# A change to a kernel

A Trainium2 kernel in raw Bass. Each change is traced through the code before it is run; then its result is given, and at the end why.

## The inputs

From the reference program:

~~~python
kernel_name = 'mk_decoder_preln_d2_seqx_r8_70d41b'
~~~

The reference program's inputs, by name, type and shape:

~~~text
x: float32 [64, 128, 128]
ctx_1024: float32 [64, 77, 128]
mask_BxS2_ik0: int32 [64, 77]
L0_attn_w_qkv: float32 [384, 128]
L0_attn_b_qkv: float32 [384]
L0_attn_w_out: float32 [128, 128]
L0_attn_b_out: float32 [128]
L0_xattn_ln_g: float32 [128]
L0_xattn_ln_b: float32 [128]
L0_xattn_Wq: float32 [128, 1024]
L0_xattn_Wkv: float32 [128, 2048]
L0_xattn_Wm: float32 [128, 1024]
L0_xattn_Wo: float32 [1024, 128]
L0_xattn_bo: float32 [128]
L0_ffn_router_w: float32 [8, 128]
L0_ffn_w1: float32 [8, 128, 512]
L0_ffn_b1: float32 [8, 512]
L0_ffn_w2: float32 [8, 512, 128]
L0_ffn_b2: float32 [8, 128]
L1_attn_W1: float32 [128, 512]
L1_attn_b1: float32 [512]
L1_attn_W2: float32 [128, 128]
L1_attn_b2: float32 [128]
L1_attn_gamma: float32 [128]
L1_attn_beta: float32 [128]
L1_xattn_Wq: float32 [128, 128]
L1_xattn_bq: float32 [128]
L1_xattn_Wk: float32 [128, 128]
L1_xattn_bk: float32 [128]
L1_xattn_Wv: float32 [128, 128]
L1_xattn_bv: float32 [128]
L1_xattn_Wo: float32 [128, 128]
L1_xattn_bo: float32 [128]
L1_ffn_w_gate: float32 [352, 128]
L1_ffn_w_up: float32 [352, 128]
L1_ffn_w_down: float32 [128, 352]
~~~

## The kernel

This version passes the check below. Parts that the changes do not touch are left out, as marked.

~~~python
from contextlib import ExitStack
import numpy as np
import concourse.bass as bass
from concourse import mybir
F32 = mybir.dt.float32
BF16 = mybir.dt.bfloat16
I32 = mybir.dt.int32
U32 = mybir.dt.uint32
ALU = mybir.AluOpType
ACT = mybir.ActivationFunctionType
AX = mybir.AxisListType
B, S, D = 64, 128, 128
H, DH = 16, 8
# ... lines 14 to 19 left out
GI = 352
# ... lines 21 to 23 left out
def due(value):
    return not isinstance(value, int) or value > 0
def inside(b):
    return not isinstance(b, int) or 0 <= b < B
# ... lines 28 to 36 left out
    def sbuf(self, name, shape, dt=F32):
        return self.ctx.enter_context(self.nc.sbuf_tensor(f"{self.stage}_{name}", list(shape), dt))
# ... lines 39 to 43 left out
def over_sequences(eng, step, n=B, head=2, tail=2):
    for b in range(head):
        step(b, b % 2, False)
    with eng.Fori(head // 2, (n - tail) // 2) as j:
        for r in range(2):
            step(2 * j + r, r, False)
    for b in range(n - tail, n):
        step(b, b % 2, b == n - 1)
# ... lines 52 to 61 left out
class NormBuffers:
    def __init__(self, mem, name="ln"):
# ... lines 64 to 67 left out
        self.xn = mem.sbuf(f"{name}_xn", [128, 2, D])
# ... lines 69 to 72 left out
        self.xn_done = mem.sem(f"{name}_xn_done")
def norm_statistics(dve, ln, x, b, p):
    if due(b - 1):
        dve.wait_ge(ln.xn_done, b - 1)
    dve.bn_stats(ln.stats[:, p], x).then_inc(ln.stats_done, 1)
    dve.wait_ge(ln.stats_done, b + 1)
def norm_moments(dve, ln, p):
    dve.bn_aggr(ln.mv[:, p], ln.stats[:, p]).then_inc(ln.moments_done, 1)
def norm_rsqrt(pool, ln, consts, b, p):
    pool.wait_ge(ln.moments_done, b + 1)
    pool.tensor_tensor(ln.var_eps[:, p:p + 1], ln.mv[:, p, 1:2], consts.eps[:, 0:1], ALU.add)\
        .then_inc(ln.eps_added, 1)
    pool.wait_ge(ln.eps_added, b + 1)
    pool.tensor_tensor(ln.rstd[:, p:p + 1], ln.var_eps[:, p:p + 1], consts.minus_half[:, 0:1], ALU.pow)\
        .then_inc(ln.rstd_done, 1)
def norm_apply(dve, ln, x, b, p):
    dve.wait_ge(ln.rstd_done, b + 1)
    dve.tensor_scalar(ln.xn[:, p], x, ln.mv[:, p, 0:1], ln.rstd[:, p:p + 1], ALU.subtract, ALU.mult)\
        .then_inc(ln.xn_done, 1)
def stage_causal_attention(nc, X, w, consts):
    with ExitStack() as ctx:
        mem = Memory(nc, ctx, "a")
# ... lines 95 to 125 left out
        xT_made, xT_copied = mem.sem("xT_made"), mem.sem("xT_copied")
# ... lines 127 to 134 left out
        ln = NormBuffers(mem, "ln")
        with nc.Block() as block:
            @block.tensor
            def _(pe):
                def transpose_x(b, p):
                    pe.wait_ge(ln.xn_done, b + 1)
                    if due(4 * b):
                        pe.wait_ge(turned, 4 * b)
                    pe.transpose(p_xT, ln.xn[:, p], consts.ident[:]).then_inc(xT_made, 1)
# ... lines 144 to 183 left out
                def project_out(b):
                    pe.wait_ge(oT_made, b + 1)
                    pe.wait_ge(vx_made, b + 3 if not isinstance(b, int) else min(b + 3, B))
                    pe.matmul(p_y, oT[:], woT[:], start=True, stop=True).then_inc(y_made, 1)
                def step(b, p, last):
                    first = isinstance(b, int) and b == 0
                    ahead = not isinstance(b, int) or b + 2 < B
# ... lines 191 to 219 left out
                over_sequences(pe, step, tail=4)
            @block.vector
            def _(dve):
                def rotate(b, p):
# ... lines 224 to 226 left out
                    for n in range(4):
                        dve.scalar_tensor_tensor(out=turn[:, n], in0=pf[:, 128 * n:128 * n + 128],
                                                 scalar=bias[:, n:n + 1], in1=rope[:, n], op0=ALU.add,
                                                 op1=ALU.mult).then_inc(turned, 1)
# ... lines 231 to 259 left out
                def attended(b, p):
# ... lines 261 to 267 left out
                    dve.tensor_tensor(oT[:], po[:, 0:128], rec[:], ALU.mult).then_inc(oT_made, 1)
                def residual(b):
                    dve.wait_ge(bo_added, b + 1)
                    dve.wait_ge(y_made, b + 1)
                    dve.tensor_tensor(X[:, b], p_y, X[:, b], ALU.add).then_inc(y_added, 1)
                def step(b, p, last):
                    first = isinstance(b, int) and b == 0
                    norm_next = not isinstance(b, int) or b + 3 < B
# ... lines 276 to 281 left out
                    if norm_next:
                        norm_statistics(dve, ln, X[:, b + 3], b + 3, 1 - p)
                    lowest(b, 3)
                    if norm_next:
                        norm_moments(dve, ln, 1 - p)
# ... lines 287 to 289 left out
                    if not first:
                        residual(b - 1)
                    if norm_next:
                        dve.wait_ge(xT_made, b + 2)
                        norm_apply(dve, ln, X[:, b + 3], b + 3, 1 - p)
                    if not last:
                        lowest(b + 1, 1)
                    if not isinstance(b, int) or b + 2 < B:
                        rotate(b + 2, p)
                    if last:
                        attended(b, p)
                        residual(b)
# ... lines 302 to 304 left out
                for b in (0, 1, 2):
                    norm_statistics(dve, ln, X[:, b], b, b % 2)
                    norm_moments(dve, ln, b % 2)
                    if due(b - 1):
                        dve.wait_ge(xT_made, b - 1)
                    norm_apply(dve, ln, X[:, b], b, b % 2)
# ... lines 311 to 315 left out
                over_sequences(dve, step, tail=4)
            @block.scalar
            def _(act):
                def copy_xT(b):
                    if due(b):
                        act.wait_ge(proj_made, b)
                    if due(b):
                        act.wait_ge(v_made, b)
                    act.wait_ge(xT_made, b + 1)
                    act.activation(xT[:], p_xT, ACT.Copy).then_inc(xT_copied, 1)
# ... lines 326 to 340 left out
                def step(b, p, last):
                    for u in range(NU):
# ... lines 343 to 348 left out
                        if u == 2 and (not isinstance(b, int) or b + 2 < B):
                            copy_xT(b + 2)
                copy_xT(0)
                copy_xT(1)
                exponentials(0, 0)
                over_sequences(act, step, tail=4)
            @block.gpsimd
            def _(pool):
                def spread_keys(b, p):
                    pool.wait_ge(roped, b + 1)
                    for u in range(NU):
                        if due(4 * b - 8 + u + 1):
                            pool.wait_ge(scored, 4 * b - 8 + u + 1)
                        pool.tensor_tensor(kx[:, p, u], qk[:, p, 1].unsqueeze(1).broadcast_to([128, NG, 128]),
                                           hsel[:, NG * u:NG * u + NG].unsqueeze(2).broadcast_to([128, NG, 128]),
                                           ALU.mult).then_inc(kx_made, 1)
                def add_bias(b):
                    pool.wait_ge(ln.xn_done, b + 1)
                    pool.tensor_tensor(X[:, b], X[:, b], bo[:], ALU.add).then_inc(bo_added, 1)
                def step(b, p, last):
                    add_bias(b)
                    if not isinstance(b, int) or b + 3 < B:
                        norm_rsqrt(pool, ln, consts, b + 3, 1 - p)
                    if not isinstance(b, int) or b + 2 < B:
                        spread_keys(b + 2, p)
                for b in (0, 1, 2):
                    norm_rsqrt(pool, ln, consts, b, b % 2)
                spread_keys(0, 0)
                spread_keys(1, 1)
                over_sequences(pool, step, tail=4)
def stage_memory_attention(nc, X, w, consts):
    NP = XH // 2
    KN = S + CK
    with ExitStack() as ctx:
        mem = Memory(nc, ctx, "b")
# ... lines 384 to 418 left out
        xT_made, xT_copied = mem.sem("xT_made"), mem.sem("xT_copied")
# ... lines 420 to 426 left out
        ln = NormBuffers(mem, "ln")
# ... lines 428 to 432 left out
        with nc.Block() as block:
            @block.sync
            def _(sp):
# ... lines 436 to 441 left out
                over_sequences(sp, step)
            @block.tensor
            def _(pe):
                def transpose_x(b, p):
                    pe.wait_ge(ln2.xn_done, b + 1)
                    if due(b - 2):
                        pe.wait_ge(y_added, b - 2)
                    pe.transpose(p_xT, ln2.xn[:, p], consts.ident[:]).then_inc(xT_made, 1)
# ... lines 450 to 508 left out
                def project_out(b):
# ... lines 510 to 512 left out
                    pe.wait_ge(xT_copied, b + 3 if not isinstance(b, int) else min(b + 3, B))
# ... lines 514 to 516 left out
                def step(b, p, last):
                    first = isinstance(b, int) and b == 0
# ... lines 519 to 544 left out
                over_sequences(pe, step)
            @block.vector
            def _(dve):
# ... lines 548 to 554 left out
                def divide(b, i):
# ... lines 556 to 563 left out
                    for h in range(2):
                        dve.tensor_scalar(pn[:, i % 2, h, 0:KN], pr[:, i % 2, h, 0:KN], rec[:, i % 2, h:h + 1],
                                          None, ALU.mult).then_inc(normed, 1)
# ... lines 567 to 573 left out
                def residual(b):
                    dve.wait_ge(y_made, b + 1)
                    dve.tensor_tensor(X[:, b], p_y, X[:, b], ALU.add).then_inc(y_added, 1)
                    dve.wait_ge(y_added, b + 1)
                    dve.tensor_tensor(X[:, b], X[:, b], bo[:], ALU.add).then_inc(x_written, 1)
                def step(b, p, last):
                    ahead = not isinstance(b, int) or b + 2 < B
                    for i in range(NP):
                        if ahead and i == 1:
                            norm_statistics(dve, ln, X[:, b + 2], b + 2, p)
                        if ahead and i == 4:
                            dve.wait_ge(ln2.xn_done, b + 1)
                            norm_apply(dve, ln, X[:, b + 2], b + 2, p)
                            dve.wait_ge(ln.xn_done, b + 3)
                            norm_statistics(dve, ln2, ln.xn[:, p], b + 2, p)
# ... lines 589 to 594 left out
                        if ahead and i == 1:
                            norm_moments(dve, ln, p)
                        if ahead and i == 4:
                            norm_moments(dve, ln2, p)
                        if ahead and i == 7:
                            dve.wait_ge(xT_made, b + 1)
                            norm_apply(dve, ln2, ln.xn[:, p], b + 2, p)
                        if i == 3 and not (isinstance(b, int) and b == 0):
                            residual(b - 1)
# ... lines 604 to 607 left out
                    if last:
                        residual(b)
# ... lines 610 to 612 left out
                for b in (0, 1):
                    norm_statistics(dve, ln, X[:, b], b, b)
                    norm_moments(dve, ln, b)
                    if due(b - 1):
                        dve.wait_ge(ln2.xn_done, b - 1)
                    norm_apply(dve, ln, X[:, b], b, b)
                    dve.wait_ge(ln.xn_done, b + 1)
                    norm_statistics(dve, ln2, ln.xn[:, b], b, b)
                    norm_moments(dve, ln2, b)
                    if due(b - 1):
                        dve.wait_ge(xT_made, b - 1)
                    norm_apply(dve, ln2, ln.xn[:, b], b, b)
# ... lines 625 to 627 left out
                over_sequences(dve, step)
            @block.scalar
            def _(act):
                def copy_xT(b):
                    if due(NC_ * b):
                        act.wait_ge(pj_made, NC_ * b)
                    act.wait_ge(xT_made, b + 1)
                    act.activation(xT[:], p_xT, ACT.Identity, bias=gain[:, 1:2], scale=gain[:, 0:1])\
                        .then_inc(xT_copied, 1)
# ... lines 637 to 683 left out
                def step(b, p, last):
                    for i in range(NP):
                        if i == 1 and not (isinstance(b, int) and b == 0):
# ... lines 687 to 695 left out
                        if i == 0 and not last:
                            copy_xT(b + 1)
# ... lines 698 to 703 left out
                copy_xT(0)
# ... lines 705 to 707 left out
                over_sequences(act, step)
            @block.gpsimd
            def _(pool):
                def step(b, p, last):
                    if not isinstance(b, int) or b + 2 < B:
                        norm_rsqrt(pool, ln, consts, b + 2, p)
                        norm_rsqrt(pool, ln2, consts, b + 2, p)
                for b in (0, 1):
                    norm_rsqrt(pool, ln, consts, b, b)
                    norm_rsqrt(pool, ln2, consts, b, b)
                over_sequences(pool, step)
def stage_route(nc, X, w, consts, routed):
    XN, gate, put_slot, get_slot, buf = routed
    EB = E * B
    with ExitStack() as ctx:
        mem = Memory(nc, ctx, "r")
# ... lines 724 to 747 left out
        xT_made, xT_copied = mem.sem("xT_made"), mem.sem("xT_copied")
# ... lines 749 to 753 left out
        ln = NormBuffers(mem, "ln")
        rows = buf.rearrange("(n p m) d -> n p (m d)", p=128, m=1024 // D)
        with nc.Block() as block:
# ... lines 757 to 762 left out
            def _(pe):
                def transpose_x(b, p):
                    if due(b - 1):
                        pe.wait_ge(xT_copied, b - 1)
                    pe.wait_ge(ln.xn_done, b + 1)
                    pe.transpose(pm[:, p, 0:128], ln.xn[:, p], consts.ident[:]).then_inc(xT_made, 1)
# ... lines 769 to 776 left out
                over_sequences(pe, step)
# ... lines 778 to 783 left out
            def _(act):
                def step(b, p, last):
                    if due(b):
                        act.wait_ge(logits_made, b)
                    act.wait_ge(xT_made, b + 1)
                    act.activation(xT[:], pm[:, p, 0:128], ACT.Copy).then_inc(xT_copied, 1)
                over_sequences(act, step)
# ... lines 791 to 793 left out
            def _(dve):
                def step(b, p, last):
                    ahead = not isinstance(b, int) or b + 2 < B
                    if ahead:
                        norm_statistics(dve, ln, X[:, b + 2], b + 2, p)
                    dve.wait_ge(logits_made, b + 1)
                    dve.tensor_scalar(logits[:, b], pl[:, 0:E], 0.0, None, ALU.add).then_inc(logits_copied, 1)
                    if ahead:
                        norm_moments(dve, ln, p)
                        dve.wait_ge(xT_made, b + 1)
                        dve.wait_ge(kept_xn, b + 1)
                        norm_apply(dve, ln, X[:, b + 2], b + 2, p)
                    if not last:
                        keep(b + 1, 1 - p)
                def keep(b, p):
                    dve.wait_ge(ln.xn_done, b + 1)
                    dve.tensor_scalar(XN[:, b], ln.xn[:, p], 1.0, None, ALU.mult).then_inc(kept_xn, 1)
                dve.memset(zeros[:], 0.0).then_inc(zeroed, 1)
                dve.memset(ones[:], 1.0).then_inc(zeroed, 1)
                for b in (0, 1):
                    norm_statistics(dve, ln, X[:, b], b, b)
                    norm_moments(dve, ln, b)
                    if due(b - 1):
                        dve.wait_ge(xT_made, b - 1)
                    if due(b - 1):
                        dve.wait_ge(kept_xn, b - 1)
                    norm_apply(dve, ln, X[:, b], b, b)
                keep(0, 0)
                over_sequences(dve, step)
# ... lines 823 to 836 left out
                chain(dve.tensor_tensor(hit[:], hit[:], per_expert(rank), ALU.mult))
                chain(dve.reciprocal(total[:], total[:]))
                chain(dve.tensor_tensor(total[:], total[:], top[:], ALU.mult))
# ... lines 840 to 854 left out
                chain(dve.tensor_tensor(place[:], place[:], one_hot[:], ALU.mult))
                chain(dve.tensor_reduce(pos[:], place[:], AX.X, ALU.add))
                chain(dve.tensor_tensor(hit[:], one_hot[:], per_expert(base), ALU.mult))
                chain(dve.tensor_reduce(start[:], hit[:], AX.X, ALU.add))
                chain(dve.tensor_scalar(kept[:], pos[:], CAP + 0.5, None, ALU.is_lt))
                chain(dve.tensor_tensor(gate[:], total[:], kept[:], ALU.mult))
                chain(dve.tensor_tensor(slot[:], start[:], pos[:], ALU.add))
                chain(dve.tensor_scalar(kept[:], kept[:], -float(1 << 20), float(1 << 20), ALU.mult, ALU.add))
# ... lines 863 to 868 left out
            def _(pool):
                for b in (0, 1):
                    norm_rsqrt(pool, ln, consts, b, b)
                def step(b, p, last):
                    if not isinstance(b, int) or b + 2 < B:
                        norm_rsqrt(pool, ln, consts, b + 2, p)
                over_sequences(pool, step)
# ... lines 876 to 882 left out
def stage_experts(nc, w, consts, buf, answers):
# ... lines 884 to 886 left out
    with ExitStack() as ctx:
        mem = Memory(nc, ctx, "e")
# ... lines 889 to 898 left out
        py = mem.psum("py", [128, 2, 512])
        w_loaded = [mem.sem("w_loaded0"), mem.sem("w_loaded1")]
        x_loaded = [mem.sem("x_loaded0"), mem.sem("x_loaded1")]
        xT_made, xT_copied = mem.sem("xT_made"), mem.sem("xT_copied")
        h_made, h_done = mem.sem("h_made"), mem.sem("h_done")
# ... lines 904 to 912 left out
        with nc.Block() as block:
            @block.sync
            def _(sp):
                def body(j):
                    for r in range(2):
# ... lines 918 to 927 left out
                        for g in range(G):
                            k = G * r + g
                            n = N * j + k
                            if due(n - 1):
                                sp.wait_ge(xT_made, n - 1)
                            sp.dma_start(xr[:, k % 2], x_rows[n]).then_inc(x_loaded[k % 2], 16)
                            if not (isinstance(j, int) and k == 0):
# ... lines 935 to 943 left out
            def _(pe):
                def transposes(j, k):
# ... lines 946 to 952 left out
                    last.then_inc(xT_made, 1)
                def up(j, k):
                    n = N * j + k
                    r = k // G
                    if k % G == 0:
                        if due(64 * (j + 1)):
                            pe.wait_ge(w_loaded[r], 64 * (j + 1))
                    pe.wait_ge(xT_copied, n + 1)
                    for f in range(NF):
                        if due(NF * (n - 1) + f + 1):
                            pe.wait_ge(h_done, NF * (n - 1) + f + 1)
                        pe.matmul(ph[:, f], w1[:, r, 128 * f:128 * f + 128], xT[:, k % 2], start=True, stop=True)\
                            .then_inc(h_made, 1)
                def down(j, k):
                    n = N * j + k
                    r = (k // G) % 2
                    if due(n - 1):
                        pe.wait_ge(y_done, n - 1)
                    pe.wait_ge(h_done, NF * n + NF)
                    for t in range(T):
                        for f in range(NF):
                            last = pe.matmul(py[:, k % 2, 128 * t:128 * t + 128], hT[:, k % 2, f, 128 * t:128 * t + 128],
                                             w2[:, r, f], start=f == 0, stop=f == NF - 1)
                    last.then_inc(y_made, 1)
                def body(j):
                    for k in range(N):
                        transposes(j, k)
                        up(j, k)
                        down(j, k)
                over_pairs(pe, body)
            @block.scalar
            def _(act):
                def body(j):
                    for k in range(N):
# ... lines 987 to 993 left out
                        for f in range(NF):
                            act.wait_ge(h_made, NF * n + f + 1)
                            act.activation(hT[:, k % 2, f], ph[:, f], ACT.Gelu, bias=b1[:, r, f:f + 1])\
                                .then_inc(h_done, 1)
                over_pairs(act, body)
            @block.vector
            def _(dve):
                def copy_xT(j, k):
                    if due(NF * (N * j + k - 1)):
                        dve.wait_ge(h_made, NF * (N * j + k - 1))
                    dve.wait_ge(xT_made, N * j + k + 1)
                    dve.tensor_copy(xT[:, k % 2], px[:, k % 2]).then_inc(xT_copied, 1)
                def body(j):
                    for k in range(N):
                        n = N * j + k
                        copy_xT(j, k)
# ... lines 1010 to 1016 left out
def stage_combine(nc, X, consts, gate, get_slot, answers):
    with ExitStack() as ctx:
        mem = Memory(nc, ctx, "c")
# ... lines 1020 to 1023 left out
        with nc.Block() as block:
# ... lines 1025 to 1034 left out
            def _(dve):
                for b in range(B):
                    dve.wait_ge(fetched[b % RING], 16 * (b // RING + 1))
                    dve.scalar_tensor_tensor(out=X[:, b], in0=y[:, b % RING], scalar=gate[:, b:b + 1],
                                             in1=X[:, b], op0=ALU.mult, op1=ALU.add).then_inc(added, 1)
def stage_moe(nc, X, w, consts):
    with ExitStack() as ctx:
        mem = Memory(nc, ctx, "m")
        gate = mem.sbuf("gate", [128, B])
# ... lines 1044 to 1046 left out
        with ExitStack() as ctx2:
            XN = Memory(nc, ctx2, "m").sbuf("XN", [128, B, D])
            stage_route(nc, X, w, consts, (XN, gate, put_slot, get_slot, buf))
        stage_experts(nc, w, consts, buf, answers)
        stage_combine(nc, X, consts, gate, get_slot, answers)
def stage_silu_attention(nc, X, w, consts):
    with ExitStack() as ctx:
        mem = Memory(nc, ctx, "d")
# ... lines 1055 to 1080 left out
        py = mem.psum("py", [128, 512])
# ... lines 1082 to 1084 left out
        xT_made, xT_copied = mem.sem("xT_made"), mem.sem("xT_copied")
# ... lines 1086 to 1093 left out
        ln = NormBuffers(mem, "ln")
        ln2 = NormBuffers(mem, "ln2")
        steps = dict(n=B + 2, head=4, tail=6)
        with nc.Block() as block:
            @block.tensor
            def _(pe):
                def transpose_x(b, p):
                    pe.wait_ge(ln.xn_done, b + 1)
                    if due(b):
                        pe.wait_ge(xT_copied, b)
                    pe.transpose(p_xT, ln.xn[:, p], consts.ident[:]).then_inc(xT_made, 1)
# ... lines 1105 to 1142 left out
                def transpose_n(b, p):
                    pe.wait_ge(ln2.xn_done, b + 1)
                    if due(b):
                        pe.wait_ge(y_added, b)
                    pe.transpose(p_nT, ln2.xn[:, p], consts.ident[:]).then_inc(nT_made, 1)
# ... lines 1148 to 1179 left out
                over_sequences(pe, step, **steps)
            @block.scalar
            def _(act):
                def copy_xT(b, p):
                    if due(b - 1):
                        act.wait_ge(uv_made, b - 1)
                    act.wait_ge(xT_made, b + 1)
                    act.activation(xT[:, p], p_xT, ACT.Copy).then_inc(xT_copied, 1)
                def activate_qk(b, p):
# ... lines 1189 to 1195 left out
                    for n in range(2):
                        act.activation(qk[:, p, n], pqk[:, 128 * n:128 * n + 128], ACT.Silu,
                                       bias=bias[:, n + 1:n + 2]).then_inc(qk_acted, 1)
                def activate_u(b, p):
# ... lines 1200 to 1202 left out
                    act.activation(uT[:, p], p_u, ACT.Silu, bias=bias[:, 0:1]).then_inc(u_acted, 1)
                def spread_values(b, p):
# ... lines 1205 to 1209 left out
                    for u in range(NU):
                        op = act.activation(o[:, u, u], i[:, u], ACT.Silu)
                    op.then_inc(vx_made, 1)
                def weigh(b, u):
# ... lines 1214 to 1217 left out
                    act.activation(at[:, u % 2].rearrange("p g q -> p (g q)"), sc[:, u % 2], ACT.Silu)\
# ... lines 1219 to 1225 left out
                def step(b, p, last):
                    for u in range(NU):
# ... lines 1228 to 1231 left out
                        if u == 0 and inside(b + 2):
                            copy_xT(b + 2, p)
# ... lines 1234 to 1242 left out
                for b in (0, 1):
                    copy_xT(b, b)
# ... lines 1245 to 1248 left out
                over_sequences(act, step, **steps)
            @block.vector
            def _(dve):
# ... lines 1252 to 1256 left out
                def spread_last(b, p):
# ... lines 1258 to 1260 left out
                    dve.tensor_tensor(qx[:, p, 3], qk[:, p, 0].unsqueeze(1).broadcast_to([128, NG, 128]),
                                      hsel[:, NG * 3:NG * 4].unsqueeze(2).broadcast_to([128, NG, 128]),
                                      ALU.mult).then_inc(qx3_made, 1)
                def gate_z(b, p):
# ... lines 1265 to 1268 left out
                    dve.scalar_tensor_tensor(out=zT[:], in0=po[:, 0:128], scalar=1.0 / S, in1=uT[:, p],
                                             op0=ALU.mult, op1=ALU.mult).then_inc(zT_made, 1)
                def copy_z(b, p):
                    if due(b - 1):
                        dve.wait_ge(ln2.xn_done, b - 1)
                    dve.wait_ge(z_back, b + 1)
                    dve.tensor_scalar(z[:, p], p_z, 1.0, None, ALU.mult).then_inc(z_copied, 1)
                def residual(b):
                    dve.wait_ge(b2_added, b + 1)
                    dve.wait_ge(y_made, b + 1)
                    dve.tensor_tensor(X[:, b], p_y, X[:, b], ALU.add).then_inc(y_added, 1)
                def step(b, p, last):
                    if inside(b - 2):
                        if due(b - 3):
                            dve.wait_ge(nT_made, b - 3)
                        norm_apply(dve, ln2, z[:, p], b - 2, p)
                    if inside(b - 1):
                        gate_z(b - 1, 1 - p)
                    if inside(b + 3):
                        norm_statistics(dve, ln, X[:, b + 3], b + 3, 1 - p)
                    if inside(b + 1):
                        spread_last(b + 1, 1 - p)
                    if inside(b + 3):
                        norm_moments(dve, ln, 1 - p)
                    if inside(b - 1):
                        copy_z(b - 1, 1 - p)
                        dve.wait_ge(z_copied, b)
                        norm_statistics(dve, ln2, z[:, 1 - p], b - 1, 1 - p)
                    if inside(b + 1):
                        bias_v(b + 1)
                    if inside(b - 1):
                        norm_moments(dve, ln2, 1 - p)
                    if inside(b + 3):
                        dve.wait_ge(xT_made, b + 2)
                        norm_apply(dve, ln, X[:, b + 3], b + 3, 1 - p)
                    if inside(b - 2):
                        residual(b - 2)
                dve.memset(vx[:], 0.0).then_inc(zeroed, 1)
                dve.wait_ge(zeroed, 1)
                for b in (0, 1, 2):
                    norm_statistics(dve, ln, X[:, b], b, b % 2)
                    norm_moments(dve, ln, b % 2)
                    if due(b - 1):
                        dve.wait_ge(xT_made, b - 1)
                    norm_apply(dve, ln, X[:, b], b, b % 2)
                bias_v(0)
                spread_last(0, 0)
                over_sequences(dve, step, **steps)
            @block.gpsimd
            def _(pool):
                def spread_queries(b, p, u):
# ... lines 1320 to 1322 left out
                    pool.tensor_tensor(qx[:, p, u], qk[:, p, 0].unsqueeze(1).broadcast_to([128, NG, 128]),
                                       hsel[:, NG * u:NG * u + NG].unsqueeze(2).broadcast_to([128, NG, 128]),
                                       ALU.mult).then_inc(qx_made, 1)
                def add_bias(b):
                    pool.wait_ge(ln.xn_done, b + 1)
                    pool.tensor_tensor(X[:, b], X[:, b], b2[:], ALU.add).then_inc(b2_added, 1)
                def step(b, p, last):
                    if inside(b):
                        add_bias(b)
                    if inside(b + 3):
                        norm_rsqrt(pool, ln, consts, b + 3, 1 - p)
                    if inside(b - 1):
                        norm_rsqrt(pool, ln2, consts, b - 1, 1 - p)
# ... lines 1336 to 1338 left out
                for b in (0, 1, 2):
                    norm_rsqrt(pool, ln, consts, b, b % 2)
# ... lines 1341 to 1343 left out
                over_sequences(pool, step, **steps)
def stage_context_attention(nc, X, w, consts):
    KP = 96
    with ExitStack() as ctx:
        mem = Memory(nc, ctx, "f")
# ... lines 1349 to 1383 left out
        xT_made, xT_copied = mem.sem("xT_made"), mem.sem("xT_copied")
# ... lines 1385 to 1392 left out
        ln = NormBuffers(mem, "ln")
        with nc.Block() as block:
            @block.sync
            def _(sp):
# ... lines 1397 to 1400 left out
                over_sequences(sp, step)
            @block.tensor
            def _(pe):
                def transpose_x(b, p):
                    pe.wait_ge(ln.xn_done, b + 1)
                    if due(2 * b):
                        pe.wait_ge(qk_made, 2 * b)
                    pe.transpose(p_xT, ln.xn[:, p], consts.ident[:]).then_inc(xT_made, 1)
# ... lines 1409 to 1450 left out
                def project_out(b):
                    pe.wait_ge(oT_made, b + 1)
                    pe.wait_ge(vx_made, b + 3 if not isinstance(b, int) else min(b + 3, B))
# ... lines 1454 to 1484 left out
                over_sequences(pe, step, tail=4)
            @block.vector
            def _(dve):
                def biases(b, p):
                    if due(4 * b - 4):
                        dve.wait_ge(scored, 4 * b - 4)
                    dve.tensor_scalar(neg[:, p], allowed[:, b], 0.5, -NEG, ALU.is_lt, ALU.mult).then_inc(neg_made, 1)
                    dve.wait_ge(proj_made, b + 1)
                    dve.tensor_scalar(qT[:, p], pf[:, 0:128], bias[:, 0:1], -DH ** -0.5, ALU.add, ALU.mult)\
# ... lines 1494 to 1519 left out
                def attended(b):
# ... lines 1521 to 1527 left out
                    dve.scalar_tensor_tensor(out=oT[:], in0=po[:, 0:128], scalar=valid[:, bass.ds(b, 1)],
                                             in1=rec[:], op0=ALU.mult, op1=ALU.mult).then_inc(oT_made, 1)
                def residual(b):
                    dve.wait_ge(bo_added, b + 1)
                    dve.wait_ge(y_made, b + 1)
                    dve.tensor_tensor(X[:, b], p_y, X[:, b], ALU.add).then_inc(y_added, 1)
                def step(b, p, last):
# ... lines 1535 to 1540 left out
                    if inside(b + 3):
                        norm_statistics(dve, ln, X[:, b + 3], b + 3, 1 - p)
                    lowest(b, 3)
                    if inside(b + 3):
                        norm_moments(dve, ln, 1 - p)
# ... lines 1546 to 1548 left out
                    if inside(b - 1):
                        residual(b - 1)
                    if inside(b + 3):
                        dve.wait_ge(xT_made, b + 2)
                        norm_apply(dve, ln, X[:, b + 3], b + 3, 1 - p)
# ... lines 1554 to 1557 left out
                    if last:
                        attended(b)
                        residual(b)
# ... lines 1561 to 1566 left out
                for b in (0, 1, 2):
                    norm_statistics(dve, ln, X[:, b], b, b % 2)
                    norm_moments(dve, ln, b % 2)
                    if due(b - 1):
                        dve.wait_ge(xT_made, b - 1)
                    norm_apply(dve, ln, X[:, b], b, b % 2)
# ... lines 1573 to 1577 left out
                over_sequences(dve, step, tail=4)
            @block.scalar
            def _(act):
                def copy_xT(b):
                    if due(b):
                        act.wait_ge(proj_made, b)
                    act.wait_ge(xT_made, b + 1)
                    act.activation(xT[:], p_xT, ACT.Copy).then_inc(xT_copied, 1)
# ... lines 1586 to 1600 left out
                def step(b, p, last):
                    for u in range(NU):
# ... lines 1603 to 1608 left out
                        if u == 2 and inside(b + 2):
                            copy_xT(b + 2)
                act.wait_ge(ready, 3)
                copy_xT(0)
                copy_xT(1)
                exponentials(0, 0)
                over_sequences(act, step, tail=4)
            @block.gpsimd
            def _(pool):
                def spread_keys(b, p):
                    pool.wait_ge(qk_made, 2 * b + 2)
                    for u in range(NU):
                        if due(4 * b - 8 + u + 1):
                            pool.wait_ge(scored, 4 * b - 8 + u + 1)
                        pool.tensor_tensor(kx[:, p, u], kT[:, p].unsqueeze(1).broadcast_to([128, NG, CK]),
                                           hsel[:, NG * u:NG * u + NG].unsqueeze(2).broadcast_to([128, NG, CK]),
                                           ALU.mult).then_inc(kx_made, 1)
                def add_bias(b):
                    pool.wait_ge(ln.xn_done, b + 1)
                    pool.tensor_tensor(X[:, b], X[:, b], bo[:], ALU.add).then_inc(bo_added, 1)
                def step(b, p, last):
                    add_bias(b)
                    if inside(b + 3):
                        norm_rsqrt(pool, ln, consts, b + 3, 1 - p)
                    if inside(b + 2):
                        spread_keys(b + 2, p)
                for b in (0, 1, 2):
                    norm_rsqrt(pool, ln, consts, b, b % 2)
                spread_keys(0, 0)
                spread_keys(1, 1)
                over_sequences(pool, step, tail=4)
# ... lines 1640 to 1643 left out
class Fp4Buffers:
    def __init__(self, mem, name, n):
        nb = n // QB
        self.amax = mem.sbuf(f"{name}_amax", [128, nb])
        self.scale = mem.sbuf(f"{name}_scale", [128, 2, nb])
        self.rscale = mem.sbuf(f"{name}_rscale", [128, nb])
        self.v = mem.sbuf(f"{name}_v", [128, n])
        self.power = mem.sbuf(f"{name}_power", [128, n])
        self.magic = mem.sbuf(f"{name}_magic", [128, 2, n])
        self.sum = mem.sbuf(f"{name}_sum", [128, 2, n])
        self.rounded = mem.sbuf(f"{name}_rounded", [128, n])
        self.q = mem.sbuf(f"{name}_q", [128, 2, n])
        self.steps = mem.sem(f"{name}_steps")
        self.round_done = mem.sem(f"{name}_round_done")
        self.q_done = mem.sem(f"{name}_q_done")
def blocks(t):
    return t.rearrange("p (n k) -> p n k", k=QB)
def per_block(t):
    return t.unsqueeze(2).broadcast_to([t.shape[0], t.shape[1], QB])
def fp4_step(dve, f, x, b, p, k):
    if k == 0:
        if due(b - 1):
            dve.wait_ge(f.q_done, b - 1)
        op = dve.tensor_reduce(f.amax[:], blocks(x), AX.X, ALU.max, apply_absolute_value=True)
    else:
        dve.wait_ge(f.steps, FP4_STEPS * b + k)
    if k == 1:
        op = dve.tensor_scalar(f.scale[:, p], f.amax[:], 1.0 / 6.0, 1e-12, ALU.mult, ALU.max)
    if k == 2:
        op = dve.reciprocal(f.rscale[:], f.scale[:, p])
    if k == 3:
        op = dve.tensor_tensor(blocks(f.v[:]), blocks(x), per_block(f.rscale[:]), ALU.mult)
    if k == 4:
        op = dve.tensor_scalar(f.power[:].bitcast(U32), f.v[:].bitcast(U32), EXPONENT_BITS, None, ALU.bitwise_and)
    if k == 5:
        op = dve.tensor_scalar(f.magic[:, p], f.power[:], 1.0, FP4_MAGIC, ALU.max, ALU.mult)
    if k == 6:
        op = dve.scalar_tensor_tensor(out=f.sum[:, p], in0=f.v[:], scalar=FP4_SHRINK, in1=f.magic[:, p],
                                      op0=ALU.mult, op1=ALU.add)
    op.then_inc(f.steps, 1)
def fp4_round(eng, f, b, p, q_read):
    if due(b):
        eng.wait_ge(f.q_done, b)
    eng.wait_ge(f.steps, FP4_STEPS * b + FP4_STEPS)
    eng.tensor_tensor(f.rounded[:], f.sum[:, p], f.magic[:, p], ALU.subtract).then_inc(f.round_done, 1)
    if due(b - 1):
        eng.wait_ge(q_read, b - 1)
    eng.wait_ge(f.round_done, b + 1)
    eng.tensor_tensor(blocks(f.q[:, p]), blocks(f.rounded[:]), per_block(f.scale[:, p]), ALU.mult)\
        .then_inc(f.q_done, 1)
def stage_fp4_ffn(nc, X, w, consts):
    TILES = [(0, 128), (128, 128), (256, GI - 256)]
    with ExitStack() as ctx:
        mem = Memory(nc, ctx, "g")
        wT = mem.sbuf("wT", [128, 2, GI])
        wdT = mem.sbuf("wdT", [128, 3, 128])
# ... lines 1700 to 1706 stand in the diff
        pg = mem.psum("pg", [128, 2, 512])
        pu = mem.psum("pu", [128, 2, 512])
        ph = mem.psum("ph", [128, 512])
        py = mem.psum("py", [128, 512])
        xT_made, xT_copied = mem.sem("xT_made"), mem.sem("xT_copied")
        gu_made, gated_done, h_done = mem.sem("gu_made"), mem.sem("gated_done"), mem.sem("h_done")
        hT_made, hT_copied = mem.sem("hT_made"), mem.sem("hT_copied")
# ... lines 1714 to 1719 stand in the diff
                def up(b, p):
                    pe.wait_ge(fx.q_done, b + 1)
                    if due(b):
                        pe.wait_ge(xT_copied, b)
                    pe.transpose(pm[:, 0:128], fx.q[:, p], consts.ident[:]).then_inc(xT_made, 1)
                    if due(b - 1):
                        pe.wait_ge(h_done, b - 1)
                    pe.wait_ge(xT_copied, b + 1)
                    pe.matmul(pg[:, p, 0:GI], xT[:], wT[:, 0], start=True, stop=True)
                    pe.matmul(pu[:, p, 0:GI], xT[:], wT[:, 1], start=True, stop=True).then_inc(gu_made, 1)
                def down(b, p):
                    pe.wait_ge(fh.q_done, b + 1)
                    if due(2 * b):
                        pe.wait_ge(hT_copied, 2 * b)
                    for t, (o, k) in enumerate(TILES):
                        last = pe.transpose(ph[0:k, 128 * t:128 * t + 128], fh.q[:, p, o:o + k], consts.ident[:])
                    last.then_inc(hT_made, 1)
                    if due(b):
                        pe.wait_ge(y_added, b)
                    pe.wait_ge(hT_copied, 2 * b + 2)
                    for t, (o, k) in enumerate(TILES):
# ... lines 1741 to 1754 stand in the diff
                    if due(b):
                        act.wait_ge(gu_made, b)
# ... lines 1757 to 1766 stand in the diff
                    act.wait_ge(hT_made, b + 1)
                    act.activation(hT[:, 0:2], ph[:, 0:256].rearrange("p (t q) -> p t q", t=2), ACT.Copy)\
# ... lines 1769 to 1836 stand in the diff
    fp4 = Fp4Buffers(mem, "w", NW)
    pt = mem.psum("pt", [128, 2, 512])
    zeroed, loaded = mem.sem("zeroed"), mem.sem("loaded")
    made, copied = mem.sem("made"), mem.sem("copied")
    loads = [(raw[:, 2, 0:GI], w["g_down"])]
    loads += [(raw[0:k, n, 128 * t:128 * t + 128], w[name][o:o + k])
              for n, name in enumerate(("g_gate", "g_up")) for t, (o, k) in enumerate(tiles)]
    with nc.Block() as block:
        @block.sync
        def _(sp):
            sp.wait_ge(zeroed, 1)
            for dst, src in loads:
                sp.dma_start(dst, src).then_inc(loaded, 16)
        @block.vector
        def _(dve):
            dve.memset(raw[:], 0.0).then_inc(zeroed, 1)
            dve.wait_ge(loaded, 16 * len(loads))
            for n in range(3):
                for k in range(FP4_STEPS):
                    fp4_step(dve, fp4, raw[:, n], n, n % 2, k)
                fp4_round(dve, fp4, n, n % 2, made)
        @block.tensor
        def _(pe):
            for n in range(3):
                if due(n - 1):
                    pe.wait_ge(copied, n - 1)
                pe.wait_ge(fp4.q_done, n + 1)
                for t in range(3):
                    last = pe.transpose(pt[:, n % 2, 128 * t:128 * t + 128],
                                        fp4.q[:, n % 2, 128 * t:128 * t + 128], consts.ident[:])
                last.then_inc(made, 1)
        @block.scalar
        def _(act):
            for n in range(3):
                act.wait_ge(made, n + 1)
                if n < 2:
                    act.activation(wT[:, n], pt[:, n % 2, 0:GI], ACT.Copy).then_inc(copied, 1)
                else:
                    act.activation(wdT[:], pt[:, n % 2, 0:NW].rearrange("p (t d) -> p t d", t=3), ACT.Copy)\
                        .then_inc(copied, 1)
class Consts:
    def __init__(self, mem):
        self.ident = mem.sbuf("ident", [128, 128])
        self.ident_bf = mem.sbuf("ident_bf", [128, 128], BF16)
        self.eps = mem.sbuf("eps", [128, 1])
        self.set = mem.sem("const_set")
        self.minus_half = mem.sbuf("minus_half", [128, 1])
STAGES = [stage_causal_attention, stage_memory_attention, stage_moe, stage_silu_attention,
          stage_context_attention, stage_fp4_ffn]
def build(nc, w, out):
    with ExitStack() as ctx:
        mem = Memory(nc, ctx, "all")
        w = w | {n: nc.dram_tensor(n, (E * CAP, D), F32, kind="Internal").ap() for n in ("scratch_x", "scratch_y")}
        X = mem.sbuf("X", [128, B, D])
        consts = Consts(mem)
        const_set = consts.set
# ... lines 1893 to 1909 left out
def laid_out(i):
# ... lines 1911 to 1914 left out
    head = feature // DH
    order = np.array([NG * g + u for u in range(NU) for g in range(NG)])
    a["hsel"] = (head[:, None] == order[None, :]).astype(np.float32)
    a["qones"] = np.broadcast_to((head[None, :] % NU == np.arange(NU)[:, None]).astype(np.float32),
# ... lines 1919 to 1967 left out
~~~

## The check

Each version is built for the chip and then run in the instruction-level simulator with its race detector on. The run must end, and the outputs must be finite and agree with the reference within bounds. A version can fail by a data race, a semaphore race, a deadlock, NaN or inf, wrong values, a read of memory that it has not written, or a refusal by the build. The simulator fills memory that was never written with NaN and refuses most reads of bytes that still belong to an earlier tile.

## Change 1, to the kernel above

~~~diff
--- before.py
+++ after.py
@@ -1700,7 +1700,7 @@
         with ExitStack() as ctx2:
             fp4_weights(nc, Memory(nc, ctx2, "h"), w, wT, wdT, consts, TILES)
         xT = mem.sbuf("xT", [128, 128])
-        gated = mem.sbuf("gated", [128, GI])
+        gated = mem.sbuf("gated", [128, 2, GI])
         h = mem.sbuf("h", [128, GI])
         hT = mem.sbuf("hT", [128, 3, 128])
         pm = mem.psum("pm", [128, 512])
@@ -1714,6 +1714,7 @@
         y_made, y_added = mem.sem("y_made"), mem.sem("y_added")
         fx, fh = Fp4Buffers(mem, "fx", D), Fp4Buffers(mem, "fh", GI)
         ln = NormBuffers(mem, "ln")
+        steps = dict(n=B + 2, head=2, tail=6)
         with nc.Block() as block:
             @block.tensor
             def _(pe):
@@ -1741,14 +1742,13 @@
                         last = pe.matmul(py[:, 0:128], hT[0:k, t], wdT[0:k, t], start=t == 0, stop=t == 2)
                     last.then_inc(y_made, 1)
                 def step(b, p, last):
-                    if not last:
-                        up(b + 1, 1 - p)
-                    if not (isinstance(b, int) and b == 0):
+                    if inside(b + 2):
+                        up(b + 2, p)
+                    if inside(b - 1):
                         down(b - 1, 1 - p)
-                    if last:
-                        down(b, p)
                 up(0, 0)
-                over_sequences(pe, step, tail=4)
+                up(1, 1)
+                over_sequences(pe, step, **steps)
             @block.scalar
             def _(act):
                 def copy_xT(b):
@@ -1757,10 +1757,10 @@
                     act.wait_ge(xT_made, b + 1)
                     act.activation(xT[:], pm[:, 0:128], ACT.Copy).then_inc(xT_copied, 1)
                 def gate(b, p):
-                    if due(b):
-                        act.wait_ge(h_done, b)
+                    if due(b - 1):
+                        act.wait_ge(h_done, b - 1)
                     act.wait_ge(gu_made, b + 1)
-                    act.activation(gated[:], pg[:, p, 0:GI], ACT.Silu).then_inc(gated_done, 1)
+                    act.activation(gated[:, p], pg[:, p, 0:GI], ACT.Silu).then_inc(gated_done, 1)
                 def copy_hT(b):
                     if due(b):
                         act.wait_ge(y_made, b)
@@ -1769,68 +1769,67 @@
                         .then_inc(hT_copied, 1)
                     act.activation(hT[0:GI - 256, 2], ph[0:GI - 256, 256:384], ACT.Copy).then_inc(hT_copied, 1)
                 def step(b, p, last):
-                    if not last:
-                        copy_xT(b + 1)
-                        gate(b + 1, 1 - p)
-                    if not (isinstance(b, int) and b == 0):
+                    if inside(b + 2):
+                        copy_xT(b + 2)
+                        gate(b + 2, p)
+                    if inside(b - 1):
                         copy_hT(b - 1)
-                    if last:
-                        copy_hT(b)
-                copy_xT(0)
-                gate(0, 0)
-                over_sequences(act, step, tail=4)
+                for b in (0, 1):
+                    copy_xT(b)
+                    gate(b, b)
+                over_sequences(act, step, **steps)
             @block.vector
             def _(dve):
                 def product(b, p):
                     if due(FP4_STEPS * b):
                         dve.wait_ge(fh.steps, FP4_STEPS * b)
                     dve.wait_ge(gated_done, b + 1)
-                    dve.tensor_tensor(h[:], pu[:, p, 0:GI], gated[:], ALU.mult).then_inc(h_done, 1)
+                    dve.tensor_tensor(h[:], pu[:, p, 0:GI], gated[:, p], ALU.mult).then_inc(h_done, 1)
                 def residual(b):
                     dve.wait_ge(y_made, b + 1)
                     dve.tensor_tensor(X[:, b], py[:, 0:128], X[:, b], ALU.add).then_inc(y_added, 1)
                 def step(b, p, last):
-                    if inside(b + 3):
-                        norm_statistics(dve, ln, X[:, b + 3], b + 3, 1 - p)
+                    if inside(b + 4):
+                        norm_statistics(dve, ln, X[:, b + 4], b + 4, p)
                     for k in range(FP4_STEPS):
-                        if k == 0:
+                        if inside(b + 3):
+                            fp4_step(dve, fx, ln.xn[:, 1 - p], b + 3, 1 - p, k)
+                        if k == 0 and inside(b):
                             dve.wait_ge(h_done, b + 1)
-                        fp4_step(dve, fh, h[:], b, p, k)
-                        if inside(b + 2):
-                            fp4_step(dve, fx, ln.xn[:, p], b + 2, p, k)
-                        if k == 1 and inside(b + 3):
-                            norm_moments(dve, ln, 1 - p)
-                        if k == 3 and inside(b - 1):
-                            residual(b - 1)
-                    if inside(b + 3):
-                        norm_apply(dve, ln, X[:, b + 3], b + 3, 1 - p)
+                        if inside(b):
+                            fp4_step(dve, fh, h[:], b, p, k)
+                        if k == 1 and inside(b + 4):
+                            norm_moments(dve, ln, p)
+                        if k == 2 and inside(b - 2):
+                            residual(b - 2)
                     if inside(b + 1):
                         product(b + 1, 1 - p)
-                    if last:
-                        residual(b)
-                for b in (0, 1, 2):
+                    if inside(b + 4):
+                        norm_apply(dve, ln, X[:, b + 4], b + 4, p)
+                for b in range(4):
                     norm_statistics(dve, ln, X[:, b], b, b % 2)
                     norm_moments(dve, ln, b % 2)
                     norm_apply(dve, ln, X[:, b], b, b % 2)
-                    if b < 2:
+                    if b < 3:
                         dve.wait_ge(ln.xn_done, b + 1)
                         for k in range(FP4_STEPS):
                             fp4_step(dve, fx, ln.xn[:, b % 2], b, b % 2, k)
                 product(0, 0)
-                over_sequences(dve, step, tail=4)
+                over_sequences(dve, step, **steps)
             @block.gpsimd
             def _(pool):
                 def step(b, p, last):
+                    if inside(b + 4):
+                        norm_rsqrt(pool, ln, consts, b + 4, p)
                     if inside(b + 3):
-                        norm_rsqrt(pool, ln, consts, b + 3, 1 - p)
-                    fp4_round(pool, fh, b, p, hT_made)
-                    if inside(b + 2):
-                        fp4_round(pool, fx, b + 2, p, xT_made)
-                for b in (0, 1, 2):
+                        fp4_round(pool, fx, b + 3, 1 - p, xT_made)
+                    if inside(b):
+                        fp4_round(pool, fh, b, p, hT_made)
+                for b in range(4):
                     norm_rsqrt(pool, ln, consts, b, b % 2)
-                    if b < 2:
-                        fp4_round(pool, fx, b, b, xT_made)
-                over_sequences(pool, step, tail=4)
+                    if b < 3:
+                        fp4_round(pool, fx, b, b % 2, xT_made)
+                over_sequences(pool, step, **steps)
 def fp4_weights(nc, mem, w, wT, wdT, consts, tiles):
     NW = 3 * 128
     raw = mem.sbuf("raw", [128, 3, NW])
~~~

### Trace

1. The diff, in order.
   - `gated` becomes `[128, 2, GI]`.
   - `steps = dict(n=B + 2, head=2, tail=6)`: b = 0, 1, then `Fori(1, 30)` giving b = 2..59, then 60..65.
   - PE: `up(b + 2, p)` and `down(b - 1, 1 - p)`, with prologue `up(0)` and `up(1)`. Touches `pm`, `pg`, `pu`, `ph`, `py`.
   - ACT: `copy_xT(b + 2)`, `gate(b + 2, p)` with `h_done` ≥ b + 1, `copy_hT(b - 1)`.
   - DVE: statistics, moments and apply move to b+4, fx steps to b+3, residual to b-2. fx now comes before fh inside k, and `product` now comes before `norm_apply`.
   - Pool: rsqrt(b+4), fx round(b+3), fh round(b), with a prologue of four.

2. Trip counts. For symbolic b, `inside` is True. In the loop, b+4 reaches 63 and b-2 starts at 0, so all indices are legal. Tail: the last `up` is up(63) at b=61, the last `down` is down(63) at b=64, and the last residual is residual(63) at b=65. Each sequence is handled once per engine.

3. `gated` slots. gate(2,0) waits `h_done` ≥ 1, so product(0) has read slot 0. product(b+1, 1-p) reads slot 1-p, which gate(b+1, 1-p) wrote, after `gated_done` ≥ b+2. The growth is 352·4 = 1408 bytes per partition; the total cannot be formed from the printed lines.

4. `pg`, `pu`. Does up(b+2) overwrite bank p while it is read? Its `pe.wait_ge(h_done, b - 1)`, taken with b+2, is `h_done` ≥ b+1, so product(b) has read `pu[:, p]`, and product(b) itself waited for gate(b). product(b+1) meanwhile uses the other bank. `xT` and `pm`: up(b+2) waits `xT_copied` ≥ b+2 before the transpose and b+3 before the matmul. `py`: down(b-1) waits `y_added` ≥ b-1, hence residual(b-2). `ph` keeps `hT_copied` ≥ 2b. These banks stay ordered.

5. Can the start deadlock? DVE prologue: apply(0) needs rsqrt(0), and fx(0) feeds round(0). Pool's round(2) waits `xT_made` ≥ 1, which up(0) gives from `q_done` 1. rsqrt(3) follows. product(0) needs `gated_done` 1, from up(0) and gate(0). up(1) needs only round(1) and `xT_copied`. At step 0, up(2) needs `h_done` 1, already due from product(0); Pool rsqrt(4) needs moments(4), issued at k=1; Pool round(3) needs fx steps 28 and `xT_made` 2. All are produced earlier or without dependence on the waiter.

6. Middle trip, b = 10. DVE residual(8) needs `y_made` 9, from PE step 9. That step first runs up(11), needing fx `q_done` 12 (Pool step 8) and `h_done` 10 (product(9), DVE step 8), then down(8), needing fh `q_done` 9 (Pool step 8). None depends on DVE step 10. apply(14) needs rsqrt(14), at the head of Pool step 10; Pool step 9 before it needs only DVE step 9 data and older transposes. No cycle.

7. The Fp4 slots. fx(b+3) at k=0 waits `q_done` ≥ b+2, so round(b+1), the previous user of the same slot of `scale`, `magic` and `sum`, is finished. fh(b) waits `q_done` ≥ b-1, likewise. `v`, `amax`, `rscale` and `power` are single but each following step waits `f.steps`. `h` is rewritten only after `fh.steps` ≥ 7(b+1). No collision in these buffers.

8. Who orders `norm_apply(b+4)`, which writes `ln.xn[:, p]`, before the next step's fx k=0, which reads it? Both run on DVE, and the Trainium skill's VectorE page says the drain between Vector instructions does not make a same-engine read-after-write safe: the tail of the just-written tile was read stale, and a semaphore or one intervening DVE instruction removed that. Here the pair needs a wait that covers the apply, or an explicit drain.

9. At prologue to step 0, apply(3) writes `xn[:, 1]`; then product(0); then norm_statistics(4) issues a later DVE instruction and waits `stats_done` ≥ 5. ScalarE and VectorE queues are strict FIFO per the skill's PSUM page, and that wait is on a DVE instruction issued after the apply. The same holds in steps 1..59, where norm_statistics(b+4) stands between. In steps 0..59 an instruction and a wait on it separate write and read, as the h_done wait did before the change.

10. Step 60 is the first without it. Step 59 (p=1) ends with product(60), then `norm_apply(dve, ln, X[:, b + 4], b + 4, p)` writing xn(63) into `xn[:, 1]`, `xn_done` becoming 64. At b=60, `inside(64)` is False, so no statistics and no `stats_done` wait. Next comes `inside(63)` True: `fp4_step(dve, fx, ln.xn[:, 1 - p], b + 3, 1 - p, k)` at k=0, which waits only `dve.wait_ge(f.q_done, b - 1)` with b=63, that is ≥ 62.

11. Does that wait cover the apply? Value 62 is round(61), done on Pool in step 58, before apply(63). `xn_done` ≥ 64 is waited nowhere in this path. The `dve.wait_ge(h_done, b + 1)` comes after the fx step now, and product(60) was issued before the apply, so it would not cover it either. In the earlier order, fx(63) ran in step 61 after `h_done` ≥ 62, raised by product(61), which followed norm_apply(63). Both protections went with the reordering.

12. The next DVE engine instruction after norm_apply(63) is therefore `tensor_reduce(f.amax[:], blocks(x), ...)` over the same `xn[:, 1]`. Only the loop's branch and an already-met wait stand between. The skill counts a wait and a loop branch as sequencer-handled, neither a completion of the apply. This is an unordered write and read of the same SBUF bytes.

13. Remaining places. Rewriting `xn[:, p]` by apply(b+4) follows fx(b+2) of the prior step, whose k=4 waited for its k=3 read. `mv[:, p]` rewritten at moments(b+4): norm_statistics(b+4) waits `xn_done` ≥ b+3, so apply(b+2) is done. X[:, b-2] is touched only by the residual by then. Nothing further found.

14. Weighing: the waits make no cycle and the slots are sound, so the run should reach step 60 of this stage. There the back-to-back read-after-write on `ln.xn[:, 1]` is certain on every schedule, and the race detector should report it before any output comparison. The small doubt is whether leaving the `Fori` orders the engine, on which the Trainium skill says nothing favourable. The forecast is a data race.

Verdict before the run: it fails with a data race (chance of passing: 9 in 100).

### Result

The version failed with a data race.

~~~text
RaceCondition: Single-core race (core 0)
READ(g_ln_xn) without proper synchronization with prior op WRITE(g_ln_xn) which is DVE instruction #7767, but this READ is only synchronized with DVE instructions through #7765.
Prior Instruction I-11209 : DVE TensorScalarPtr wait:S[g_ln_rstd_done]>=R[DVE_tmp_11136] out=[dt.float32@g_ln_xn_set+128:[[256, 128], [1, 128]]] in=[dt.float32@all_X_set:R[DVE_tmp_11134][[8192, 128], [1, 128]], dt.float32@g_ln_mean_var_set+2:[[4, 128], [1, 1]], dt.float32@g_ln_rstd_set+1:[[2, 128], [1, 1]]] op0=AluOpType.subtract reverse0=False op1=AluOpType.mult reverse1=False apply_transpose=False is_tensor_scalar_addr=False is_scalar_tensor_tensor=False is_tensor_tensor_scan=False negate_second_output=False  update:S[g_ln_xn_done]++1
Current Instruction I-11213 : DVE TensorReduce wait:S[g_fx_q_done]>=62 out=[dt.float32@g_fx_amax_set:[[8, 128], [1, 8]]] in=[dt.float32@g_ln_xn_set+128:[[256, 128], [16, 8], [1, 16]]] op=AluOpType.max axis=AxisListType.X apply_absolute_value=True  update:S[g_fx_steps]++1
~~~

## Why change 1 failed

Another version passed the same check. Against the failing version:

~~~diff
--- before.py
+++ after.py
@@ -1792,6 +1792,8 @@
                     if inside(b + 4):
                         norm_statistics(dve, ln, X[:, b + 4], b + 4, p)
                     for k in range(FP4_STEPS):
+                        if k == 0 and inside(b + 3):
+                            dve.wait_ge(ln.xn_done, b + 4)
                         if inside(b + 3):
                             fp4_step(dve, fx, ln.xn[:, 1 - p], b + 3, 1 - p, k)
                         if k == 0 and inside(b):
~~~

The message names `norm_apply` writing `ln.xn` slot 1 (`g_ln_xn_set+128`, I-11209) and the `tensor_reduce` of fx step k=0 reading it (I-11213). The reduce's `S[g_fx_q_done]>=62` is `b - 1` with b = 63, so this is step 60. The last loop trip, b = 59, ends `product(60, 0)`, then `norm_apply(dve, ln, X[:, b + 4], b + 4, p)` for 63. At step 60 `inside(64)` is False, so `norm_statistics` and its `stats_done` wait vanish, and fx(63) reads at once. `q_done` 62 only proves round(61), which precedes that apply. The latest proof on DVE is the `fh.steps` ≥ 420 wait in product(60), which covers the last fh(59) step, the instruction before product(60); that fits synchronisation through #7765, with the apply as #7767. In steps 0 to 59 the statistics wait covers the apply. Before the change, fx(63) ran in step 61 after `h_done` ≥ 62, raised by product(61), issued after that apply.

The added `dve.wait_ge(ln.xn_done, b + 4)` asks for 64, exactly apply(63)'s increment: a cure.

The deciding rule is from the VectorE page, and the message enforces it: the drain between Vector instructions and their queue order do not make a same-engine read-after-write safe. Its measured stale reads were a `[P,1]` statistic and a tile's tail; here the reader starts at column 0, so actual chip damage is not settled and not run.

The trace in hindsight. Steps 10 to 12 decided it: the statistics wait disappears at b = 60, and `q_done` ≥ 62 names round(61). Recounted: 59 + 4 = 63, slot 1, `xn_done` 64 unwaited, matching the message's slot and threshold. The result settles step 14's doubt about leaving the `Fori`: it gave the checker no ordering. The report arising first at step 60 also fits step 9's closing of steps 0 to 59. Step 3's space total stayed open on the printed lines; the version was built and ran.

To carry over. When a same-engine consumer is moved next to its producer across a loop step, check the drain steps where `inside` guards remove the intervening instruction and its wait, and ask which semaphore value then proves that write.
